# A change to a kernel

A Trainium2 kernel in raw Bass. Each change is traced through the code before it is run; then its result is given, and at the end why.

## The inputs

From the reference program:

~~~python
kernel_name = 'mk_metaformer_d2_conv_nchw384_1a81e6'
~~~

The reference program's inputs, by name, type and shape:

~~~text
x: float32 [4, 384, 32, 32]
L0_conv_x_proj_weight: float32 [4, 44, 384]
L0_conv_dt_projs_weight: float32 [4, 384, 12]
L0_conv_dt_projs_bias: float32 [4, 384]
L0_conv_A_logs: float32 [1536, 16]
L0_conv_Ds: float32 [1536]
L0_conv_ln_weight: float32 [384]
L0_conv_ln_bias: float32 [384]
L0_ffn_c_fc_1: float32 [1536, 32]
L0_ffn_c_fc_2: float32 [1, 12]
L0_ffn_c_proj_1: float32 [32, 1536]
L0_ffn_c_proj_2: float32 [12, 1]
L1_conv_in_proj_w: float32 [1536, 384]
L1_conv_conv_w: float32 [768, 4]
L1_conv_conv_b: float32 [768]
L1_conv_x_proj_w: float32 [56, 768]
L1_conv_dt_proj_w: float32 [768, 24]
L1_conv_dt_proj_b: float32 [768]
L1_conv_A_log: float32 [768, 16]
L1_conv_D: float32 [768]
L1_conv_out_proj_w: float32 [384, 768]
L1_conv_ln_gamma: float32 [384]
L1_conv_ln_beta: float32 [384]
L1_ffn_gate_w: float32 [384, 4]
L1_ffn_gate_b: float32 [4]
L1_ffn_w1: float32 [4, 384, 1536]
L1_ffn_b1: float32 [4, 1536]
L1_ffn_w2: float32 [4, 1536, 384]
L1_ffn_b2: float32 [4, 384]
~~~

## The kernel

This version passes the check below. Parts that the changes do not touch are left out, as marked.

~~~python
from contextlib import ExitStack
import numpy as np
import concourse.bass as bass
import concourse.mybir as mybir
ALU = mybir.AluOpType
ACT = mybir.ActivationFunctionType
AX = mybir.AxisListType
F32 = mybir.dt.float32
F32R = mybir.dt.float32r
BF16 = mybir.dt.bfloat16
EXP_LN, GELU, SILU = "natural_log_exp_and_others", "gelu_and_others", "silu_and_others"
P = 128
# ... lines 13 to 16 left out
HALF = 512
NH = L // HALF
N = 16
# ... lines 20 to 31 left out
E, HID = 4, 1536
HT = HID // P
SLICE = 3
SLICES = HT // SLICE
TT = L // P
# ... lines 37 to 66 left out
def load_weights(p, m, st, image):
    nc, io = p.nc, p.io
    with nc.Block() as block:
# ... lines 70 to 89 left out
        def _(eng):
            eng.memset(m.eps5[:, :], 1e-5).then_inc(st.own, 1)
            eng.memset(m.eps6[:, :], 1e-6).then_inc(st.own, 1)
            eng.wait_ge(st.small, 16 * 6)
            eng.tensor_scalar(m.minus_mean[:, :], m.mean_mat[:, :], -1.0, None, ALU.mult).then_inc(st.own, 1)
            eng.tensor_tensor(m.less_mean[:, :], m.ident[:, :], m.mean_mat[:, :], ALU.subtract).then_inc(st.own, 1)
            for kt in range(CT):
                a = VEC["c2"][0] + kt
                eng.tensor_scalar(m.kin[:, kt, :], m.kmask[:, kt, :], m.vec[:, a:a + 1], None,
                                  ALU.mult).then_inc(st.own, 1)
            eng.tensor_tensor(m.kout[0:2 * RANK, :], m.emask[0:2 * RANK, :], m.c2p[0:2 * RANK, :],
                              ALU.mult).then_inc(st.own, 1)
            eng.wait_ge(st.exped, 2)
            eng.tensor_scalar(m.A0[:, :], m.A0[:, :], -1.0, None, ALU.mult).then_inc(st.own, 1)
            eng.tensor_scalar(m.A1[:, :], m.A1[:, :], -1.0, None, ALU.mult).then_inc(st.own, 1)
            d = m.vec[:, VEC["D0"][0]:VEC["D0"][1]].rearrange("p (k t) -> p t k", t=CT)
            eng.tensor_reduce(m.Dsum[:, :], d, AX.X, ALU.add).then_inc(st.own, 1)
# ... lines 107 to 111 left out
def layer_norm(p, m, st, src, dst, sq, rstd, eps, loaded):
    nc, ps = p.nc, m.ps
    with nc.Block() as block:
# ... lines 115 to 118 left out
        def _(eng):
            for c in range(NH):
                eng.wait_ge(loaded[c], 16)
                for k in range(CT):
                    mm = eng.matmul(ps[:, c, :], m.mean_mat[:, :], src[:, k, cols(c)], start=k == 0, stop=k == CT - 1)
# ... lines 124 to 130 left out
        def _(eng):
            for c in range(NH):
                eng.wait_ge(st.mean, c + 1)
                for k in range(CT):
                    eng.tensor_tensor(dst[:, k, cols(c)], src[:, k, cols(c)], ps[:, c, :],
# ... lines 136 to 153 left out
def lane_scans(p, m, st, directions, lanes, rows, turn=None, load_ahead=None, norms=None):
    nc, ps, low = p.nc, m.ps, m.low
    STEPS = len(lanes) * N
    TILES = len(lanes) // len(directions)
    SLOTS, RING, CRING, BRING, HELD, LEAD, LAG = 2, 4, 4, 3, 4, 2, 3
# ... lines 159 to 172 left out
    prod = m.prods
# ... lines 174 to 177 left out
    def by_pool(s):
        return s % N not in OWN
    tensor_before = [0]
    pool_before = [0]
    for step in range(STEPS):
        tensor_before.append(tensor_before[-1] + by_tensor(step))
        pool_before.append(pool_before[-1] + by_pool(step))
    pool_drives = [step for step in range(STEPS) if not by_tensor(step)]
    def led(s):
        return s - tensor_before[s]
    def pooled(s):
        return pool_before[s]
    def own(s):
        return s - pool_before[s]
    add_order = [a for b in range(STEPS + LAG) for a in ([b - LAG] if b >= LAG and by_pool(b - LAG) else []) +
                 ([b] if b < STEPS and not by_pool(b) else [])]
    place = {a: k + 1 for k, a in enumerate(add_order)}
    own_steps = [step for step in range(STEPS) if not by_pool(step)]
    pool_steps = [step for step in range(STEPS) if by_pool(step)]
# ... lines 197 to 200 left out
    for d in range(len(directions)):
        begin = d * TILES * N - N + BUILD_AT if d else -2
# ... lines 203 to 210 left out
    def slot(s):
        return flat(2 + 2 * (s % SLOTS))
# ... lines 213 to 220 left out
    def fresh(i):
        return i < len(lanes) and i % TILES == 0
    def projects(i):
        return (i + 1) % TILES == TILES - 1 and i + 2 < len(lanes)
# ... lines 225 to 246 left out
    def vacated(eng, s):
        if s >= SLOTS:
            old = s - SLOTS
            if by_pool(old):
                eng.wait_ge(st.scanned, old + 1)
            else:
                eng.wait_ge(st.prod, own(old) + 1)
    with nc.Block() as block:
        @block.sync
        def _(eng):
# ... lines 257 to 268 left out
            def load_c(s):
                d = lanes[s // N].direction
                if s >= CRING:
                    old = s - CRING
                    if by_pool(old):
                        eng.wait_ge(st.pooled, pooled(old) + 1)
                    else:
                        eng.wait_ge(st.prod, own(old) + 1)
# ... lines 277 to 293 left out
            for s in range(STEPS):
# ... lines 295 to 297 left out
                if s + CRING < STEPS:
# ... lines 299 to 305 left out
                if load_ahead is not None and s == STEPS - N + 8:
                    eng.wait_ge(st.driven, tensor_before[STEPS - N + STATES[2] + 1])
# ... lines 308 to 313 left out
        def _(eng):
# ... lines 315 to 343 left out
            def project(i, c):
# ... lines 345 to 349 left out
                for k, src in enumerate(x.kts):
                    mm = eng.matmul(ps[0:BC + x.rank, WORK + c, :], x.wx(k), src[:, cols(c)], start=k == 0,
                                    stop=k == len(x.kts) - 1)
                mm.then_inc(st.projected, 1)
            def turn_b(d):
                if d:
                    eng.wait_ge(st.du_kept, d * TILES)
# ... lines 357 to 391 left out
            def add(s):
                i = s // N
                if by_pool(s):
                    src = m.held[pooled(s) % HELD]
                    eng.wait_ge(st.pooled, pooled(s) + 1)
                else:
                    src = prod
                    eng.wait_ge(st.prod, own(s) + 1)
# ... lines 400 to 404 left out
                for k in range(TT):
                    mm = eng.matmul(in_bank(0, k), src[:, block_of(k)], m.ident[:, :],
# ... lines 407 to 426 left out
            for s in range(STEPS + LAG):
                i, n = s // N, s % N
                if s + 1 < STEPS and by_tensor(s + 1):
                    drive(s + 1)
                if s >= LAG and by_pool(s - LAG):
                    add(s - LAG)
                if s >= STEPS:
# ... lines 434 to 436 left out
                if not by_pool(s):
# ... lines 438 to 454 left out
        def _(eng):
            eng.preload_act_table_set(EXP_LN)
            def take_centred(i, at):
# ... lines 458 to 461 left out
                eng.activation(centred[:, k, :], ps[:, WORK + at % 2, :], ACT.Copy).then_inc(norms.st.centred, 1)
# ... lines 463 to 473 left out
            def take_projection(i, c):
# ... lines 475 to 483 left out
                eng.activation(low[0:BC + x.rank, cols(c)], ps[0:BC + x.rank, WORK + c, :],
                               ACT.Copy).then_inc(st.low, 1)
            def keep_b(d):
                eng.wait_ge(st.b_turned, d + 1)
                eng.activation(m.b_turned[:, d % 2, :], ps[:, WORK + 1 if d else 0, 0:TT * N], ACT.Copy).then_inc(st.b_kept, 1)
            def build(d, n, half):
                if half == 0 and d:
                    eng.wait_ge(st.driven, tensor_before[(d * TILES - 1) * N + n + 1])
                eng.wait_ge(st.b_kept, d + 1)
                for k in range(half * TT // 2, (half + 1) * TT // 2):
                    ins = eng.activation(diagonal(n)[:, block_of(k)], m.ident[:, :], ACT.Copy, scale=scales(d, k, n))
                ins.then_inc(st.diagonal, 1)
            def keep_du(i):
# ... lines 497 to 499 left out
                eng.activation(m.du_turned[i % 2], flat(WORK), ACT.Copy).then_inc(st.du_kept, 1)
# ... lines 501 to 511 left out
            def decay(s):
# ... lines 513 to 516 left out
                if by_tensor(s):
                    if s >= RING:
                        eng.wait_ge(st.scanned, s - RING + 1)
                else:
                    to = slot(s)
# ... lines 522 to 524 left out
            def copy_sum(i):
# ... lines 526 to 528 left out
                eng.activation(m.du[:, i % 2, :], flat(0), ACT.Copy).then_inc(st.copied, 1)
# ... lines 530 to 537 left out
            for s in range(STEPS):
# ... lines 539 to 552 left out
                if turn is not None and n == 14 and i < CT:
                    u, ut = turn
                    eng.activation(ut[:, i, :].rearrange("p (w h) -> p w h", w=WW),
                                   u[:, i, :].rearrange("p (h w) -> p w h", w=WW), ACT.Copy).then_inc(st.turned, 1)
# ... lines 557 to 572 left out
        def _(eng):
# ... lines 574 to 577 left out
            def drive(s):
# ... lines 579 to 582 left out
                if s >= RING:
                    eng.wait_ge(st.scanned, s - RING + 1)
                eng.tensor_tensor(ring[s % RING], m.du[:, i % 2, :], m.B[j % BRING], ALU.mult).then_inc(st.dbu, 1)
            def weigh(s):
                h = m.held[pooled(s) % HELD]
                eng.wait_ge(st.c[s % CRING], 16 * (s // CRING + 1))
                eng.wait_ge(st.scanned, s + 1)
                eng.tensor_tensor(h, h, m.C[:, s % CRING, :], ALU.mult).then_inc(st.pooled, 1)
# ... lines 591 to 594 left out
            for s in range(STEPS + 1):
# ... lines 596 to 598 left out
                if s + LEAD < STEPS and not by_tensor(s + LEAD):
                    drive(s + LEAD)
                if s and by_pool(s - 1):
                    weigh(s - 1)
        @block.vector
        def _(eng):
# ... lines 605 to 611 left out
            def scan(s):
                flip = (lambda ap: ap[:, ::-1]) if lanes[s // N].reverse else (lambda ap: ap)
                eng.wait_ge(st.decay, s + 1)
                if by_tensor(s):
                    eng.wait_ge(st.driven, tensor_before[s + 1])
                    decays, drives = ring[s % RING], slot(s)
                else:
                    eng.wait_ge(st.dbu, led(s) + 1)
                    decays, drives = slot(s), ring[s % RING]
                to = slot(s)
                if by_pool(s):
                    if pooled(s) >= HELD:
                        eng.wait_ge(st.summed, place[pool_steps[pooled(s) - HELD]])
                    to = m.held[pooled(s) % HELD]
                eng.tensor_tensor_scan(flip(to), flip(decays), flip(drives), 0.0, ALU.mult, ALU.add).then_inc(st.scanned, 1)
            def weigh(s):
                eng.wait_ge(st.c[s % CRING], 16 * (s // CRING + 1))
                if own(s):
                    eng.wait_ge(st.summed, place[own_steps[own(s) - 1]])
                eng.wait_ge(st.scanned, s + 1)
                eng.tensor_tensor(prod, slot(s), m.C[:, s % CRING, :], ALU.mult).then_inc(st.prod, 1)
# ... lines 633 to 643 left out
            for s in range(STEPS):
                i, n = s // N, s % N
                scan(s)
                if not by_pool(s):
                    weigh(s)
                if ends_norm[i] is not None and n == variance_at(i) + BEHIND + 1:
                    normalize(i)
                if i and n == take_at(i):
                    take(i - 1)
                if n == delta_at(i) and i + 1 < len(lanes):
                    delta(i + 1)
            take(len(lanes) - 1)
def fused_scans(p, m, g, st, moved, directions, tiles, rows, guests, pattern, ending, out, following=None, turn=None, load_ahead=None,
                late=None, gates=None, products=None, inputs=None):
    nc, ps, low = p.nc, m.ps, m.low
    TILES = tiles
    GROUPS = [(d, c) for d, x in enumerate(directions) for c in ((1, 0) if x.reverse else (0, 1))]
    LANES = len(GROUPS) * TILES
    STEPS = LANES * N
    SLOTS, DRIVES, PRODS, HELD, BRING = 4, 3, 3, 3, 3
    PAIRS = N // 2
    PROJECT_AT, LOW_AT, STORE_AT = 11, 13, 15
    COPY_AT, BACK_AT, TAKE_AT, SUM_AT, DELTA_AT = 2, 4, 7, 8, 4
    SKIP_TAKE_AT = 9
    BEHIND = 2
    GATE_AT, PRODUCT_AT, OUT_AT, OUT_COPY_AT = 9, 6, 9, 11
    gated = range(1, TILES + 1) if products is not None else ()
    product_of = {TILES + 2 + f: f for f in range(CT)} if products is not None else {}
    INPUT_AT, INPUT_PLACE_AT, INPUT_TAKE_AT = 6, 9, 11
    input_lanes = sorted(inputs.at) if inputs is not None else []
    input_of = {i: k for k, i in enumerate(input_lanes)}
    input_done = {inputs.at[i]: k + 1 for k, i in enumerate(input_lanes)} if inputs is not None else {}
    TURN_AT, TURN_PLACE_AT, TURN_TAKE_AT = 11, 14, 15
    turned_of = {i: i for i in range(TT)} if late is not None else {}
    PAIR = QUARTER // P
    C_AT = {6: (0,), 8: (1,), 9: (2,), 11: (3,), 13: (4,), 15: (5,)}
    C_LATE = {1: (6,), 3: (7,)}
    PER = HT
    UNITS = len(guests) * E * PER
    HRING, WRING = 4, 2
    def by_pool(s):
        return s % N % 3 == 1
    FIRST_OF_TWO = (0, 2, 8, 11, 14)
    def weighed_late(s):
        return s % N in FIRST_OF_TWO
    LANE_POOL = sum(by_pool(n) for n in range(N))
    pool_steps = [s for s in range(STEPS) if by_pool(s)]
    own_steps = [s for s in range(STEPS) if not by_pool(s)]
    def pooled(s):
        return s // N * LANE_POOL + sum(by_pool(n) for n in range(s % N))
    def own(s):
        return s - pooled(s)
    lane_order = [a for b in range(N) for a in ([b - 1] if b and weighed_late(b - 1) else []) +
                  ([] if by_pool(b) or weighed_late(b) else [b]) +
                  ([b - BEHIND] if b >= BEHIND and by_pool(b - BEHIND) else [])]
    def added(s):
        return s // N * N + lane_order.index(s % N) + 1
    def group(s):
        return s // (TILES * N)
    def first_half(s):
# ... lines 704 to 713 stand in the diff
    def carry(s):
        return m.carry[:, s % (TILES * N):s % (TILES * N) + 1]
    def fresh(i):
        return i < LANES and i % TILES == 0
    def reverse(s):
        return directions[GROUPS[group(s)][0]].reverse
    def lane(i):
        d, c = GROUPS[i // TILES]
        return directions[d], i % TILES, c
    held = [m.held[:, b, :] for b in range(HELD)]
    prods = [m.prods[:, b, :] for b in range(PRODS)]
    def pair_at(v, part):
        i = v // len(pattern)
        return i * N + (ending if i == LANES - 1 else pattern)[v % len(pattern)][part]
    PAIRS_IN = UNITS // 2
    ups = {pair_at(v, 0) + k: 2 * v + k for v in range(PAIRS_IN) for k in range(2)}
    gelus = {pair_at(v, 1): v for v in range(PAIRS_IN)}
    downs = {pair_at(v, 2) + k: 2 * v + k for v in range(PAIRS_IN) for k in range(2)}
    evicts = {pair_at(v, 2) + 4: (v + 1) * 2 // PER - 1 for v in range(PAIRS_IN) if (v + 1) * 2 % PER == 0}
    LAST = max([STEPS] + [s + 7 for s in evicts])
    def chunk(k):
        return guests[k // E][0]
    def total(b):
        return ps[:, 5 + b, 0:C]
    def residual(t):
        return g.xt[:, t, :] if t < TT - PAIR else late.xt[:, t - TT + PAIR, :]
    def hidden(u):
        return ps[:, 7, u % 2 * QUARTER:(u % 2 + 1) * QUARTER]
    places = [("projection", 0), ("delta", 0)]
    for step in range(STEPS):
        if fresh(step // N + 2) and step % N == PROJECT_AT:
            places.append(("projection", step // N + 2))
        if step // N + 1 < LANES and step % N == DELTA_AT:
            places.append(("delta", step // N + 1))
        if step // N and step % N == SUM_AT:
            places.append(("sum", step // N - 1))
        if step // N in product_of and step % N == OUT_AT:
            places.append(("out", product_of[step // N]))
        if step // N in input_of and step % N == INPUT_PLACE_AT:
            places.append(("input", input_of[step // N]))
        if step // N in turned_of and step % N == TURN_PLACE_AT:
            places.append(("residual", turned_of[step // N]))
        places.append(("step", step))
    places.append(("sum", LANES - 1))
    place_of = {what: at for at, what in enumerate(places)}
    def bank(what, k):
        return ps[:, 1 + place_of[what, k] % SLOTS, :]
# ... lines 761 to 767 stand in the diff
    def vacated(eng, what, k):
        if place_of[what, k] < SLOTS:
            return
        before, b = places[place_of[what, k] - SLOTS]
        if before == "projection":
            eng.wait_ge(st.low, b // TILES + 1)
        elif before == "delta":
            eng.wait_ge(st.delta, b + 1)
        elif before == "sum":
            eng.wait_ge(st.taken, b + 1)
        elif before == "out":
            eng.wait_ge(st.out_taken, b + 1)
        elif before == "input":
            eng.wait_ge(st.input_taken, b + 1)
        elif before == "residual":
            eng.wait_ge(st.x_taken, b + 1)
        elif by_pool(b):
            eng.wait_ge(st.scanned, b + 1)
# ... lines 786 to 792 stand in the diff
            def store_rows(t):
                eng.wait_ge(st.low, t + 1)
                eng.dma_start(rows[t % 2], low[0:BC, :]).then_inc(st.stored, 16)
            def load_b(b):
                s = 2 * b
                t = group(s)
                if b >= BRING:
                    eng.wait_ge(st.dbu, s - 2 * BRING + 2)
                if s % N == 0:
                    eng.wait_ge(st.stored, 16 * (t + 1))
                pair = rows[t % 2, s % N:s % N + 2, :].rearrange("(o r) l -> o (r l)", o=1)
                eng.dma_start(m.B[b % BRING], pair.to_broadcast([P, L])).then_inc(st.b[b % BRING], 16)
            def load_c(t, q):
                if t:
                    old = (t * TILES - 1) * N + 2 * q + 2
                    eng.wait_ge(st.prod, own(old))
                    eng.wait_ge(st.pooled, pooled(old))
                eng.wait_ge(st.stored, 16 * (t + 1))
                pair = rows[t % 2, N + 2 * q:N + 2 * q + 2, :].rearrange("(o r) l -> o (r l)", o=1)
                eng.dma_start(m.C[:, 2 * q:2 * q + 2, :].rearrange("p r l -> p (r l)"),
                              pair.to_broadcast([P, L])).then_inc(st.c[q], 16)
            def load_w1(w):
                e, t = w * SLICE // PER % E, w * SLICE % PER
                if w >= WRING:
                    eng.wait_ge(st.hidden, (w - WRING + 1) * SLICE)
                eng.dma_start(g.w1[:, w % WRING, :, :],
                              p.io["w1"][:, e, :, t * P:(t + SLICE) * P]).then_inc(st.w1[w % WRING], 16)
            def load_w2(w):
                e, t = w * SLICE // PER % E, w * SLICE % PER
                if w >= WRING:
                    eng.wait_ge(st.down, (w - WRING + 1) * SLICE)
                eng.dma_start(g.w2[:, w % WRING, :, :],
                              p.io["w2"][:, e, t:t + SLICE, :]).then_inc(st.w2[w % WRING], 16)
            def load_input(k):
                f, _ = inputs.at[input_lanes[k]]
                if k:
                    eng.wait_ge(st.input, k)
                eng.dma_start(inputs.w[:, :, :], p.io["w_in"][:, :, DI + f * P:DI + (f + 1) * P]).then_inc(st.w_input, 16)
            def exchange(q):
                here, there = (slice(v.start // P, v.stop // P) for v in guests[q])
                eng.wait_ge(st.evicted, (q + 1) * E * PAIR)
                eng.dma_start(out.rearrange("p k l -> p (k l)").rearrange("p (t c) -> p t c", c=C)[:, there, :],
                              g.xt[:, here, :]).then_inc(moved.sent, 16)
            if late is not None:
                load_c(0, 0)
                load_c(0, 1)
                load_b(2)
            if guests:
                load_w1(0)
            p.clear_last(eng, st)
            for s in range(LAST + 8):
                i, n = s // N, s % N
                t = i // TILES
                if s < STEPS:
                    if n % 2 == 1 and s // 2 + BRING < STEPS // 2:
# ... lines 848 to 867 left out
                    if fresh(i + 2) and n == STORE_AT:
                        store_rows((i + 2) // TILES)
# ... lines 870 to 890 left out
        def _(eng):
            def project(i, half):
                x, _, c = lane(i)
                if half == 0 and x.turned:
                    eng.wait_ge(st.turned, TILES)
# ... lines 896 to 904 left out
            def dt_product(i):
                x, j, c = lane(i)
                eng.wait_ge(st.low, i // TILES + 1)
# ... lines 908 to 911 left out
            def add(s):
                i, n = s // N, s % N
                if by_pool(s):
                    src = held[pooled(s) % HELD]
                    eng.wait_ge(st.pooled, pooled(s) + 1)
                else:
                    src = prods[own(s) % PRODS]
                    eng.wait_ge(st.prod, own(s) + 1)
                if n == 0 and i:
                    eng.wait_ge(st.copied, i)
                for k in range(HALF // P):
                    at = slice(k * P, (k + 1) * P)
                    mm = eng.matmul(ps[:, 0, at], src[:, at], m.ident[:, :], start=n == 0 and k == 0,
                                    stop=added(s) == (i + 1) * N, is_transpose=True, skip_group_check=True)
                mm.then_inc(st.summed, 1)
            def product(f, half):
                if half == 0:
                    eng.wait_ge(st.ahead, 16)
                    eng.wait_ge(st.gated, TILES)
                    vacated(eng, "out", f)
                for k in range(half * CT, (half + 1) * CT):
                    mm = eng.matmul(bank("out", f), products.w[:, k, f * P:(f + 1) * P], products.z[:, k, cols(0)],
                                    start=k == 0, stop=k == TILES - 1, skip_group_check=True)
# ... lines 935 to 981 left out
                    eng.wait_ge(st.w2[w % WRING], 16 * (w // WRING + 1))
                if u % PER == 0 and k:
                    eng.wait_ge(st.evicted, k * PAIR)
                eng.wait_ge(st.gelu, u + 1)
                for b in range(PAIR):
                    mm = eng.matmul(total(b), g.h[:, u % HRING, b * P:(b + 1) * P], g.w2[:, w % WRING, t, :],
                                    start=u % PER == 0, stop=u % PER == PER - 1, skip_group_check=True)
                mm.then_inc(st.down, 1)
            for s in range(LAST):
                i, n = s // N, s % N
                if s in ups and n == 0:
                    up(ups[s])
                if s < STEPS:
                    if n and weighed_late(s - 1):
                        add(s - 1)
                    if not by_pool(s) and not weighed_late(s):
                        add(s)
                    if n >= BEHIND and by_pool(s - BEHIND):
                        add(s - BEHIND)
                    if i and n == BACK_AT:
                        back(i - 1)
                    if i in product_of and n in (PRODUCT_AT, PRODUCT_AT + 1):
                        product(product_of[i], n - PRODUCT_AT)
                    if i in input_of and n == INPUT_AT:
                        gate_product(input_of[i])
                    if fresh(i + 2) and n in (PROJECT_AT - 3, PROJECT_AT - 2):
                        project(i + 2, n - PROJECT_AT + 3)
                    if i + 1 < LANES and n == DELTA_AT - 3:
                        dt_product(i + 1)
                    if i in turned_of and n == TURN_AT:
                        turn_residual(turned_of[i])
                if s == STEPS - 1:
                    back(LANES - 1)
                if s in ups and n:
                    up(ups[s])
                if s in downs:
                    down(downs[s])
        @block.scalar
        def _(eng):
            eng.preload_act_table_set(EXP_LN)
            def take_projection(i):
                x, _, _ = lane(i)
                eng.wait_ge(st.projected, i // TILES + 1)
                eng.wait_ge(st.dt, i)
                eng.wait_ge(st.stored, 16 * (i // TILES))
                eng.activation(low[0:BC + x.rank, :], bank("projection", i)[0:BC + x.rank, :], ACT.Copy).then_inc(st.low, 1)
            def magnitude(i):
                eng.wait_ge(st.dt, i + 1)
                if i >= 2:
                    eng.wait_ge(st.dbu, (i - 1) * N)
                eng.activation(m.du[i % 2], bank("delta", i), ACT.Abs).then_inc(st.magnitude, 1)
            def exp_of(i):
                eng.wait_ge(st.magnitude, i + 1)
                eng.activation(m.du[i % 2], m.du[i % 2], ACT.Exp, scale=-1.0).then_inc(st.exped, 1)
            def log_of(i):
# ... lines 1037 to 1044 stand in the diff
                    eng.wait_ge(st.delta, i + 1)
                vacated(eng, "step", s)
                x, j, _ = lane(i)
                eng.activation(slot(s), m.delta[i % 2], ACT.Exp, scale=x.A(j, n)).then_inc(st.decay, 1)
            def copy_out(f):
                eng.wait_ge(st.out, f + 1)
                eng.activation(products.y[:, f, cols(0)], bank("out", f), ACT.Copy).then_inc(st.out_taken, 1)
            def take_residual(t):
                eng.wait_ge(st.x_turned, t + 1)
                eng.activation(residual(t), bank("residual", t)[:, 0:C], ACT.Copy).then_inc(st.x_taken, 1)
            def take_gate(q):
                f, c = inputs.at[input_lanes[q]]
                eng.preload_act_table_set(SILU)
                eng.wait_ge(st.input, q + 1)
                eng.activation(inputs.z[:, f, cols(c)], bank("input", q), ACT.Silu).then_inc(st.input_taken, 1)
                if q == 0:
                    for to, src in inputs.silus:
                        eng.activation(to, src, ACT.Silu).then_inc(st.late_silu, 1)
                eng.preload_act_table_set(EXP_LN)
            def copy_sum(i):
                eng.wait_ge(st.summed, (i + 1) * N)
                if i:
                    eng.wait_ge(st.back, i)
                eng.activation(m.turned_sum, ps[:, 0, :], ACT.Copy).then_inc(st.copied, 1)
            def make_diagonal(i):
                x, j, _ = lane(i)
                if x.skip is not None:
                    if i:
                        eng.wait_ge(st.back, i)
                    eng.activation(m.diagonal[:, :], m.ident[:, :], ACT.Identity, scale=x.skip(j)).then_inc(st.diagonal, 1)
            def take_skipped(i):
                x, j, c = lane(i)
                if x.skip is not None:
                    eng.wait_ge(st.back, i + 1)
                    eng.activation(x.kts[j][:, cols(c)], bank("sum", i), ACT.Copy).then_inc(st.taken, 1)
            def gelu(u):
                b = VEC["b1"][0] + u // PER % E * HT + u % PER
                eng.wait_ge(st.hidden, u - u % 2 + 2)
                if u >= HRING:
                    eng.wait_ge(st.down, u - HRING + 1)
                eng.activation(g.h[:, u % HRING, :], hidden(u), ACT.Gelu,
                               bias=m.vec[:, b:b + 1]).then_inc(st.gelu, 1)
            for s in range(LAST):
                i, n = s // N, s % N
                for b in keeps.get(s, ()):
                    keep(b)
                if s < STEPS:
                    decay(s)
                    if i and n == COPY_AT:
                        copy_sum(i - 1)
                        make_diagonal(i - 1)
                    if i and n == SKIP_TAKE_AT:
                        take_skipped(i - 1)
                    if i in product_of and n == OUT_COPY_AT:
                        copy_out(product_of[i])
                    if i in input_of and n == INPUT_TAKE_AT:
                        take_gate(input_of[i])
                    if i in turned_of and n == TURN_TAKE_AT:
                        take_residual(turned_of[i])
                    if turn is not None and n == 14 and i < TILES:
                        u, ut = turn
                        eng.activation(ut[:, i, :].rearrange("p (w h) -> p w h", w=WW),
                                       u[:, i, :].rearrange("p (h w) -> p w h", w=WW),
                                       ACT.Copy).then_inc(st.turned, 1)
                    if fresh(i + 2) and n == LOW_AT:
                        take_projection(i + 2)
                    if i + 1 < LANES and n == DELTA_AT + 1:
                        magnitude(i + 1)
                        exp_of(i + 1)
                        log_of(i + 1)
                if s == STEPS - 1:
                    copy_sum(LANES - 1)
                    make_diagonal(LANES - 1)
                    take_skipped(LANES - 1)
                if s in gelus:
                    gelu(2 * gelus[s])
                    gelu(2 * gelus[s] + 1)
                    eng.preload_act_table_set(EXP_LN)
        @block.gpsimd
        def _(eng):
            def du(i):
                x, j, c = lane(i)
                eng.wait_ge(st.delta, i + 1)
                if inputs is not None and i >= TILES:
                    eng.wait_ge(st.late_silu, len(inputs.silus))
                eng.tensor_tensor(m.du[i % 2], m.delta[i % 2], x.kts[j][:, cols(c)],
                                  ALU.mult).then_inc(st.du, 1)
            def drive(s):
                i, n = s // N, s % N
                b = s // 2
                if n == 0:
                    eng.wait_ge(st.du, i + 1)
                eng.wait_ge(st.b[b % BRING], 16 * (b // BRING + 1))
                if s >= DRIVES:
                    eng.wait_ge(st.scanned, s - DRIVES + 1)
                eng.tensor_tensor(m.dBu[:, s % DRIVES, :], m.du[i % 2], m.B[b % BRING][:, cols(s % 2)],
                                  ALU.mult).then_inc(st.dbu, 1)
            def weigh(s):
                h = held[pooled(s) % HELD]
# ... lines 1144 to 1151 stand in the diff
                eng.tensor_copy(late.un[:, :, :], g.un[:, :, rest]).then_inc(st.aside, 1)
            for s in range(STEPS):
                i, n = s // N, s % N
                drive(s)
                if n >= BEHIND and by_pool(s - BEHIND):
                    weigh(s - BEHIND)
                if n == 8 and i + 1 < LANES:
                    du(i + 1)
        @block.vector
        def _(eng):
            def delta(i):
                eng.wait_ge(st.logged, i + 1)
                if i >= 2:
                    eng.wait_ge(st.decay, (i - 1) * N)
                    eng.wait_ge(st.du, i - 1)
                eng.scalar_tensor_tensor(out=m.delta[i % 2], in0=bank("delta", i), scalar=0.0, in1=m.du[i % 2],
                                         op0=ALU.max, op1=ALU.add).then_inc(st.delta, 1)
            def scan(s):
                flip = (lambda ap: ap[:, ::-1]) if reverse(s) else (lambda ap: ap)
                eng.wait_ge(st.decay, s + 1)
# ... lines 1172 to 1182 stand in the diff
                        eng.wait_ge(st.summed, added(pool_steps[pooled(s) - HELD]))
                    to = held[pooled(s) % HELD]
                eng.tensor_tensor_scan(flip(to), flip(slot(s)), flip(m.dBu[:, s % DRIVES, :]), initial,
                                       ALU.mult, ALU.add).then_inc(st.scanned, 1)
            def weigh(s):
                n = s % N
                eng.wait_ge(st.c[n // 2], 16 * (group(s) + 1))
                if own(s) >= PRODS:
                    eng.wait_ge(st.summed, added(own_steps[own(s) - PRODS]))
                eng.wait_ge(st.scanned, s + 1)
                eng.tensor_tensor(prods[own(s) % PRODS], slot(s), m.C[:, n, :], ALU.mult).then_inc(st.prod, 1)
            def take(i):
                x, j, c = lane(i)
                if x.skip is not None:
                    return
                eng.wait_ge(st.back, i + 1)
                if i >= TILES:
                    eng.wait_ge(st.taken, i - TILES + 1)
                x.take(eng, j, c, bank("sum", i)).then_inc(st.taken, 1)
            def gate(k):
                eng.wait_ge(st.taken, k + 1)
                if (k, 0) in input_done:
                    eng.wait_ge(st.input_taken, input_done[k, 0])
                eng.tensor_tensor(products.z[:, k, cols(0)], products.z[:, k, cols(0)], products.y[:, k, cols(0)],
                                  ALU.mult).then_inc(st.gated, 1)
            def evict(k):
                e, (here, there) = k % E, guests[k // E]
                eng.wait_ge(st.down, (k + 1) * PER)
                if late is not None and e == 0:
                    eng.wait_ge(st.x_taken, here.stop // P)
                if k:
                    eng.wait_ge(st.evicted, k * PAIR)
                for b in range(PAIR):
                    t, w = here.start // P + b, there.start // P + b
                    eng.scalar_tensor_tensor(out=g.xt[:, t, :], in0=total(b), scalar=g.weights[:, e, w:w + 1],
                                             in1=g.xt[:, t, :], op0=ALU.mult, op1=ALU.add).then_inc(st.evicted, 1)
            for s in range(LAST):
                i, n = s // N, s % N
                if s < STEPS:
                    scan(s)
                    if i + 1 < LANES and n == DELTA_AT + 1:
                        delta(i + 1)
                    if n and weighed_late(s - 1):
                        weigh(s - 1)
                    if not by_pool(s) and not weighed_late(s):
                        weigh(s)
                    if n == TAKE_AT and i:
                        take(i - 1)
                    if i in gated and n == GATE_AT:
                        gate(i - 1)
                if s == STEPS - 1:
                    take(LANES - 1)
                if s in evicts:
                    evict(evicts[s])
def to_experts(p, m, st, r_norm, u_norm, w_out, y, z, u, un, following, r, gates, first, done, sent=None):
# ... lines 1238 to 1240 left out
    sq, rstd, h, x = m.prod, m.Cb[:, 0, :], m.h, m.x
# ... lines 1242 to 1246 left out
    with nc.Block() as block:
# ... lines 1248 to 1265 left out
        def _(eng):
# ... lines 1267 to 1275 left out
            def mean(norm, src, b, q):
                if norm is r_norm and q < done:
                    src = y
# ... lines 1279 to 1284 left out
                for k in range(CT):
                    mm = eng.matmul(bank(b, q), m.mean_mat[:, :], src[:, k, PARTS[q]], start=k == 0, stop=k == CT - 1)
# ... lines 1287 to 1336 left out
        def _(eng):
            eng.preload_act_table_set(EXP_LN)
            def copy(q, f):
                eng.wait_ge(st.product, (q - done) * CT + f + 1)
                eng.activation(h[:, f, PARTS[q]], bank(f, q), ACT.Copy).then_inc(st.copied, 1)
# ... lines 1342 to 1382 left out
            eng.activation(first.low[0:BC + R0, :], ps[0:BC + R0, 0, :], ACT.Copy).then_inc(first.st.low, 1)
# ... lines 1384 to 1396 left out
            eng.activation(r.turned[0:E * TT, :], ps[0:E * TT, 2, 0:P], ACT.Copy).then_inc(st.taken, 1)
# ... lines 1398 to 1405 left out
        def _(eng):
# ... lines 1407 to 1417 left out
            def centre(norm, src, dst, b, q):
                eng.wait_ge(norm.mean, q + 1)
                for k in range(CT):
                    eng.tensor_tensor(dst[:, k, PARTS[q]], src[:, k, PARTS[q]], bank(b, q),
# ... lines 1422 to 1434 left out
            def best_two():
# ... lines 1436 to 1444 left out
                for e in range(E):
                    mine = pr[:, :, e:e + 1].to_broadcast([P, TT, E])
                    if e:
                        eng.tensor_tensor(r.over[:, e, :, 0:e], pr[:, :, 0:e], mine[:, :, 0:e],
                                          ALU.is_ge).then_inc(st.compared, 1)
                    if e < E - 1:
                        eng.tensor_tensor(r.over[:, e, :, e:E - 1], pr[:, :, e + 1:E], mine[:, :, e + 1:E],
# ... lines 1452 to 1489 left out
def between_scans(p, m, st, t, ys, xin, z, moved=None, first=None):
# ... lines 1491 to 1494 left out
    UNITS = NH * FT
# ... lines 1496 to 1502 left out
    rstd, sq = m.Cb[:, 0, :], m.prod
# ... lines 1504 to 1512 left out
    def acc(f, c):
        return m.prod[:, f % 3, cols(c)]
    def out_bank(r):
        return ps[:, OUTS[r % len(OUTS)], :]
    with nc.Block() as block:
# ... lines 1518 to 1559 left out
        def _(eng):
            def mean(q):
                src, c = norm_of(q)[0], q % NH
# ... lines 1563 to 1566 left out
                for k in range(CT):
                    mm = eng.matmul(ps[:, MEAN[q], :], m.mean_mat[:, :], src[:, k, cols(c)], start=k == 0, stop=k == CT - 1)
# ... lines 1569 to 1663 left out
        def _(eng):
# ... lines 1665 to 1687 left out
            def high(c):
                eng.wait_ge(st.normed, THIRD + c + 1)
                eng.activation(t.u_hi[:, :, cols(c)], normed(c), ACT.Copy).then_inc(st.high, 1)
            def take(c, f):
# ... lines 1692 to 1696 left out
                eng.activation(t.xs[:, n % XRING, TAPS - 1:], out_bank(r), ACT.Copy).then_inc(st.copied, 1)
                if c:
                    eng.wait_ge(st.halo, f + 1)
                else:
                    eng.wait_ge(st.zeros, 1)
                    eng.activation(t.halo[:, 1, f, :], out_bank(r)[:, HALF - TAPS + 1:], ACT.Copy).then_inc(st.halo, 1)
                eng.activation(t.xs[:, n % XRING, 0:TAPS - 1], t.halo[:, c, f, :], ACT.Copy).then_inc(st.copied, 1)
# ... lines 1704 to 1739 left out
            for n in range(NH * DT1):
# ... lines 1741 to 1750 left out
                if first is not None and n == DT1 + 1:
                    eng.wait_ge(first.st.ones, 1)
                    eng.wait_ge(first.st.projected, 1)
                    eng.activation(first.low[0:BC + R1, :], ps[0:BC + R1, 7, :], ACT.Copy).then_inc(first.st.low, 1)
# ... lines 1755 to 1769 left out
        def _(eng):
            def centre(q):
                (src, dst), c = norm_of(q), q % NH
                eng.wait_ge(st.mean, q + 1)
                for k in range(CT):
                    eng.tensor_tensor(dst[:, k, cols(c)], src[:, k, cols(c)], ps[:, MEAN[q], :],
# ... lines 1776 to 1848 left out
def to_last_experts(p, m, g, st, r_norm, u_norm, moe, w_out, y, z, un, done, sent):
# ... lines 1850 to 1852 left out
    sq, rstd, h, x = m.prod, m.Cb[:, 0, :], m.h, m.x
# ... lines 1854 to 1856 left out
    with nc.Block() as block:
# ... lines 1858 to 1864 left out
        def _(eng):
# ... lines 1866 to 1874 left out
            def mean(norm, src, b, q):
                if norm is r_norm and q < done:
                    src = y
# ... lines 1878 to 1883 left out
                for k in range(CT):
                    mm = eng.matmul(bank(b, q), m.mean_mat[:, :], src[:, k, PARTS[q]], start=k == 0, stop=k == CT - 1)
# ... lines 1886 to 1925 left out
        def _(eng):
            eng.preload_act_table_set(EXP_LN)
            def copy(q, f):
                eng.wait_ge(st.product, (q - done) * CT + f + 1)
                eng.activation(h[:, f, PARTS[q]], bank(f, q), ACT.Copy).then_inc(st.copied, 1)
# ... lines 1931 to 1941 left out
            def high(q):
# ... lines 1943 to 1946 left out
                eng.activation(g.u_hi[:, :, PARTS[q]], un[:, :, PARTS[q]], ACT.Copy).then_inc(moe.u_high, 1)
# ... lines 1948 to 1986 left out
        def _(eng):
# ... lines 1988 to 1991 left out
            def centre(norm, src, dst, b, q):
                eng.wait_ge(norm.mean, q + 1)
                for k in range(CT):
                    eng.tensor_tensor(dst[:, k, PARTS[q]], src[:, k, PARTS[q]], bank(b, q),
# ... lines 1996 to 2038 left out
def expert_slice(p, g, st, eng, i):
    e, s, slot = i // SLICES, i % SLICES, i % 2
    w = SLICE * P
    eng.dma_start(g.raw1[:, slot, :, :], p.io["w1"][:, e, :, s * w:(s + 1) * w]).then_inc(st.got[slot], 16)
    eng.dma_start(g.raw2[:, slot, :, :], p.io["w2"][:, e, s * SLICE:(s + 1) * SLICE, :]).then_inc(st.got[slot], 16)
def low_weights(g, st, eng, i):
    slot = i % 2
    eng.wait_ge(st.high, 2 * i + 2)
    eng.wait_ge(st.got[slot], 32 * (i // 2 + 1))
    for raw, hi, lo in ((g.raw1, g.w1_hi, g.w1_lo), (g.raw2, g.w2_hi, g.w2_lo)):
        if i >= 2:
            eng.wait_ge(st.down, (i - 1) * SLICE * NH)
        eng.tensor_tensor(lo[:, slot, :, :], raw[:, slot, :, :], hi[:, slot, :, :].bitcast(F32),
# ... lines 2052 to 2060 left out
def experts(p, m, g, st, image, out):
    nc, ps = p.nc, m.ps
    UNITS = SLICE * NH
    ALL = E * SLICES * UNITS
    RING = 3
    FIRST_ROW = 12
    ROWS = E * NH
    LEAD = 1
# ... lines 2069 to 2071 left out
        eng.matmul(out_ap, w_hi, x_hi, start=start, stop=False, skip_group_check=True)
        eng.matmul(out_ap, w_hi, x_lo, start=False, stop=False, skip_group_check=True)
        return eng.matmul(out_ap, w_lo, x_hi, start=False, stop=stop, skip_group_check=True)
    with nc.Block() as block:
# ... lines 2076 to 2089 left out
        def _(eng):
# ... lines 2091 to 2099 left out
            def high(i):
                slot = i % 2
                eng.wait_ge(st.got[slot], 32 * (i // 2 + 1))
                for raw, hi in ((g.raw1, g.w1_hi), (g.raw2, g.w2_hi)):
# ... lines 2104 to 2106 left out
                    eng.activation(hi[:, slot, :, :], raw[:, slot, :, :], ACT.Copy).then_inc(st.high, 1)
# ... lines 2108 to 2214 left out
        def _(eng):
# ... lines 2216 to 2223 left out
            def up(i, v):
                slot, u = i % 2, i * UNITS + v
# ... lines 2226 to 2234 left out
                for k in range(CT):
                    w = slice(t * P, (t + 1) * P)
                    mm = passes(eng, ps[:, 6 + u % 2, :], g.w1_hi[:, slot, k, w], g.w1_lo[:, slot, k, w],
                                g.u_hi[:, k, cols(c)], g.u_lo[:, k, cols(c)], k == 0, k == CT - 1)
                mm.then_inc(st.hidden, 1)
            def down(i, v):
                e, s, slot, u = i // SLICES, i % SLICES, i % 2, i * UNITS + v
# ... lines 2242 to 2245 left out
                for f in range(CT):
                    w = slice(f * P, (f + 1) * P)
                    mm = passes(eng, ps[:, 2 * f + c, :], g.w2_hi[:, slot, t, w], g.w2_lo[:, slot, t, w],
# ... lines 2249 to 2264 left out
def build(nc, io, out, rows, half_rows, normed, gates):
    with ExitStack() as ctx:
        p = Program(nc, io)
        banks = ctx.enter_context(nc.psum_tensor("banks", [P, 8, HALF], F32))
# ... lines 2269 to 2277 left out
        s_load = stage("load", "small", "alog", "big", "own", "exped")
# ... lines 2279 to 2282 left out
        s_scan = stage("scan", "projected", "ones", "low", "stored", "dt", "magnitude", "exped", "logged", "delta", "du",
                       "turned", "kept", "kept_held", "decay", "dbu", "scanned", "prod", "pooled", "summed", "copied",
# ... lines 2285 to 2307 left out
        with ExitStack() as conv:
            m = Named(ps=banks, **resident, **tensors(nc, conv, [
                    ("h", [P, CT, L], F32),
                    ("prod", [P, CT, L], F32),
# ... lines 2312 to 2320 left out
            def scan_tensors(stack, name):
# ... lines 2322 to 2325 left out
                return Named(m, low=lane[:, 0:2, :].rearrange("p a n -> p (a n)"), ring=[m.h[:, 0, :], m.h[:, 1, :]] + [named["more"][:, k, :] for k in range(2)],
                             held=[m.h[:, 2, :], m.prod[:, 1, :], m.prod[:, 2, :], named["more"][:, 2, :]], prods=m.prod[:, 0, :],
                             B=[m.Bb[:, 0, :], m.Bb[:, 1, :], named["more"][:, 3, :]], du_turned=[m.Cb[:, 0, :], m.Cb[:, 1, :]],
                             b_turned=lane[:, 2, 0:2 * TT * N].rearrange("p (d k) -> p d k", d=2), **named)
            def first_image():
# ... lines 2331 to 2338 left out
                layer_norm(p, m, s_norm[0], m.x, u, m.prod, rstd, m.eps6, loaded=s_image.loaded)
# ... lines 2340 to 2342 left out
                for d, (k, take) in enumerate(order):
                    src = ut if k % 2 else u
                    directions.append(Named(kts=[src[:, t, :] for t in range(CT)],
                                            wx=lambda t, k=k: m.w0x[:, k, t, :], rank=R0, turned=k % 2 == 1))
                    for j in range(CT):
                        lanes.append(Named(direction=d, u=src[:, j, :], A=m.A0, a_at=k * N * CT + j,
# ... lines 2349 to 2354 left out
            def half_scan_tensors(stack, name, rows_C=None):
# ... lines 2356 to 2361 left out
                named = dict(low=low_0, C=rows_C, carry=named["carry"], delta=[delta_0, named["delta"][:, :]],
                             du=[du_0, named["du"][:, :]])
                return Named(m, B=[m.Bb[:, 0, :], m.Bb[:, 1, :], m.Cb[:, 0, :]],
                             dBu=m.h[:, 0:2, :].rearrange("p a (b n) -> p (a b) n", n=HALF)[:, 0:3, :],
                             held=m.h[:, 1:3, :].rearrange("p a (b n) -> p (a b) n", n=HALF)[:, 1:4, :],
                             prods=m.prod[:, 0:2, :].rearrange("p a (b n) -> p (a b) n", n=HALF)[:, 0:3, :],
                             turned_sum=m.prod[:, 1, cols(1)], **named)
# ... lines 2369 to 2431 left out
            def shared_scans(name, late, before, following, u_halves, rows_C):
                with ExitStack() as scans:
# ... lines 2434 to 2446 left out
                    with ExitStack() as ring:
                        w_z = tensors(nc, ring, [(f"w_z_{name}", [P, CT, P], F32)])[f"w_z_{name}"]
                        left = [(f, c) for c in range(NH) for f in range(DT1) if f not in EARLY_GATES[c]]
                        inputs = Named(w=w_z, u=u_halves, z=z, silus=[(xin[:, f, cols(1)], m.prod[:, f % 3, cols(1)]) for f in LATE_SILUS], at=dict(zip((0, 1, 2, 5, 6, 7), left)))
# ... lines 2451 to 2482 left out
            def image(name, late, out, following):
                with ExitStack() as kept:
                    made = tensors(nc, kept, [(f"xt_{name}", [P, TT - QUARTER // P, C], F32), (f"gates_{name}", [E, L], F32),
# ... lines 2486 to 2523 left out
def kernel(**inputs):
# ... lines 2525 to 2546 left out
    block = np.arange(C)[:, None] // KR == np.arange(RANK)[None]
    arrays = {
        "x": np.concatenate([a["x"], a["x"][:1]]).reshape(B + 1, CT, P, L).transpose(0, 2, 1, 3),
        "ident": np.eye(P, dtype=np.float32),
        "mean_mat": np.full((P, P), 1.0 / C, np.float32),
# ... lines 2552 to 2584 left out
~~~

## The check

Each version is built for the chip and then run in the instruction-level simulator with its race detector on. The run must end, and the outputs must be finite and agree with the reference within bounds. A version can fail by a data race, a semaphore race, a deadlock, NaN or inf, wrong values, a read of memory that it has not written, or a refusal by the build. The simulator fills memory that was never written with NaN and refuses most reads of bytes that still belong to an earlier tile.

## Change 1, to the kernel above

~~~diff
--- before.py
+++ after.py
@@ -704,10 +704,7 @@
         return group(s) % 2 == 0
     def kept(s):
         block = TILES * N
-        full, at = s // (2 * block), min(s % (2 * block), block)
-        both = full * block + at
-        theirs = full * TILES * LANE_POOL + pooled(at)
-        return both - theirs, theirs
+        return s // (2 * block) * block + min(s % (2 * block), block)
     def last_state(s, src):
         at = 0 if reverse(s) else HALF - 1
         return src[:, at:at + 1]
@@ -761,7 +758,7 @@
     def slot(s):
         return bank("step", s)
     keeps = {}
-    for b in own_steps:
+    for b in range(STEPS):
         if first_half(b):
             until = place_of["step", b] + SLOTS
             keeps.setdefault(max(s for s in range(b, b + SLOTS + 1) if place_of["step", s] <= until), []).append(b)
@@ -786,7 +783,7 @@
         else:
             eng.wait_ge(st.prod, own(b) + 1)
             if first_half(b):
-                eng.wait_ge(st.kept, kept(b + 1)[0])
+                eng.wait_ge(st.kept, kept(b + 1))
     with nc.Block() as block:
         @block.sync
         def _(eng):
@@ -1037,8 +1034,13 @@
                 eng.wait_ge(st.exped, i + 1)
                 eng.activation(m.du[i % 2], m.du[i % 2], ACT.Ln, bias=1.0).then_inc(st.logged, 1)
             def keep(s):
-                eng.wait_ge(st.prod, own(s) + 1)
-                eng.activation(carry(s), last_state(s, slot(s)), ACT.Copy).then_inc(st.kept, 1)
+                if by_pool(s):
+                    eng.wait_ge(st.scanned, s + 1)
+                    src = held[pooled(s) % HELD]
+                else:
+                    eng.wait_ge(st.prod, own(s) + 1)
+                    src = slot(s)
+                eng.activation(carry(s), last_state(s, src), ACT.Copy).then_inc(st.kept, 1)
             def decay(s):
                 i, n = s // N, s % N
                 if n == 0:
@@ -1144,8 +1146,7 @@
                 eng.wait_ge(st.c[s % N // 2], 16 * (group(s) + 1))
                 eng.wait_ge(st.scanned, s + 1)
                 if first_half(s):
-                    eng.tensor_copy(carry(s), last_state(s, h)).then_inc(st.kept_held, 1)
-                    eng.wait_ge(st.kept_held, kept(s + 1)[1])
+                    eng.wait_ge(st.kept, kept(s + 1))
                 eng.tensor_tensor(h, h, m.C[:, s % N, :], ALU.mult).then_inc(st.pooled, 1)
             if late is not None:
                 rest = slice(L - QUARTER, L)
@@ -1172,11 +1173,7 @@
                 eng.wait_ge(st.dbu, s + 1)
                 to, initial = slot(s), 0.0
                 if not first_half(s):
-                    mine, theirs = kept(s - TILES * N + 1)
-                    if by_pool(s):
-                        eng.wait_ge(st.kept_held, theirs)
-                    else:
-                        eng.wait_ge(st.kept, mine)
+                    eng.wait_ge(st.kept, kept(s - TILES * N + 1))
                     initial = carry(s)
                 if by_pool(s):
                     if pooled(s) >= HELD:
~~~

### Trace

1. Hunks in order.
 - `kept(s)` returns one count instead of a pair.
 - `keeps` ranges over all first-half steps, not only `own_steps`.
 - `vacated` waits `st.kept >= kept(b + 1)`.
 - `keep(s)` on the scalar engine gains a pool branch: wait `st.scanned`, read `held[...]`, write `carry(s)`.
 - gpsimd `weigh` loses its copy into `carry` and its `kept_held` increment and wait, and waits on `st.kept`.
 - The second-half vector scan waits on `st.kept` alone.

2. Count. Let block = TILES*N. `kept(s)` gives the number of first-half steps below s. kept(1)=1, kept(block)=block, kept(block+5)=block, and kept(2*block+3)=block+3. Step b is kept once the count is kept(b+1), provided keeps run in order of b. The key is the largest s with `place_of["step", s] <= until`, and `until` grows with b, so keys never decrease. Each list is appended in order of b. One engine alone increments `st.kept`, so the count names a definite set.

3. Range of the keys. Does `place_of["step", s]` ever miss? b is first-half only, and `GROUPS` holds two groups per direction, so a second half follows the last b. b+4 stays below STEPS and every key is inside `range(LAST)`.

4. Races on `held`. The scan writes `held[pooled(s) % 3]`. `keep` waits `scanned >= s+1` and reads column 0 or 511. gpsimd `weigh` overwrites `held` in place after `eng.wait_ge(st.kept, kept(s + 1))`, whose count includes this keep. The next scan into that buffer waits `st.summed` for the add that follows the weigh. Both orders run through completion semaphores.

5. Races on `carry`. The second-half scan at s waits `kept(s - TILES*N + 1)`. At s=block that is 1, at s=block+1 (pool) it is 2, and at s=2*block-1 it is block. Each covers the column read. Overwriting happens at step 2*block+x, by a keep that waits for `scanned` or `prod` of that step. The old reader is an earlier vector scan, which the later scan's `st.scanned` count covers. The removed gpsimd copy was the other writer of these columns. All of them are now written by scalar under the same name, so no NaN column is left.

6. Slots. For an own step, `vacated` still demands `prod` and the keep. For a pool step it demands `scanned` only. Does the pool keep touch the slot? No, `src = held[...]`, so `scanned` is enough. An SBUF-to-SBUF Copy of [128,1] on scalar is legal, as is the PSUM source for own steps.

7. Deadlock, basic chain. gpsimd at iteration b+2 has issued `drive(b+2)` and now waits in `weigh(b)` for keep(b). Scalar runs that at K(b), at most b+4, before `decay(K)`. The decays before it have places below place(b)+4, so they vacate places before b. Example b=4, i>0: places 4,5,6,7,sum give K=7; decays 5 and 6 come first. They need only older scans, prods and keeps. `drive(b+3)`, which gpsimd withholds, is needed for none of these.

8. Does older `prod` need the blocked `pooled(b)`? Vector `weigh(12)` waits for added(8), three own steps back (11, 9, 8). PE's `add(8)` at n=9 is preceded by `add(4)` but not by `add(7)` or `add(10)`. `weigh(9)` needs added(5). For n=0 the wait is added(12) of the previous lane, which stands ahead of `add(10)`. Each requirement lies on an older step.

9. Lane edge. `copy_sum(i-1)` at scalar n=2 waits for all 16 adds, including pool step 13, whose weigh now needs keep(13). K(13)=17 (n=1 of the next lane), or 16 with a residual place. Keeps open the iteration, so it runs before `copy_sum` at 18. For the last lane the group is a second half and has no keep.

10. Middle of a lane: PE waiting while scalar must advance.
 - The delta place at n=4 reuses the bank of step 0, kept at K=3. Scalar passes n=2 on the previous lane's adds, which PE issued before `dt_product` at n=1.
 - The sum place at n=8 follows step 4 by four, so its bank needs scanned(4). `drive(4)` stands behind `weigh(1)` on gpsimd, needing keep(1) at K=4; scalar gets there through decays 2, 3 and `copy_sum`, with no need of the current `back`. Where `back` waits is left out, but this closes even if it waits there.
 - The input place at 9 (i>0) reuses step 6: keep(6) at K=8. PE has passed `add(4)`, whose keep is at 7.

11. Scalar waiting for PE while PE waits for a later keep. `take_projection` at n=13 needs `project`, at PE n=9 at the latest, behind `add(7)`, whose keep is at 10. `magnitude` at n=5 needs PE n=1, behind add(13) of the previous lane. `take_gate` at 11 needs PE n=6, behind keep(4) at 7 or 8. `take_residual` at 15 needs PE n=11, behind keep(7); `add(10)` comes only at n=12. If PE's residual waits on a projection's `low`, scalar 13 first does keep(10), which waits scanned(10); that needs drive(10), behind keep(7), and added(1). Closed.

12. `gelu` waits `st.hidden` for a pair whose second `up` stands at PE iteration a+1, behind a possible pool add of a-1 with its keep at scalar a+3 at the latest. A gelu at scalar a+2 or earlier could therefore close a cycle. `pattern` and `ending` are left out, so the spacing cannot be checked. The other printed PE-to-scalar pairs (1 to 5, 9 to 13, 7 to 11, 11 to 15, 6 to 11) leave at least four steps, and scalar runs up to four slots ahead. An equal spacing would be safe. This remains the open risk.

13. Leftovers. `kept_held` stays a named semaphore with no increment and no wait. No printed line still indexes `kept(...)`.

14. Weighing. Values are unchanged, the orders on `held`, `carry` and the banks are complete, and no cycle follows from the printed lines. The riskiest new access is scalar's read of `held`, closed by `eng.wait_ge(st.kept, kept(s + 1))` before the in-place multiply. The forecast is a pass, with deadlock through the unseen guest pattern as the main alternative.

Verdict before the run: it passes the check (chance of passing: 83 in 100).

### Result

The version passed the check.

## Why change 1 passed

A near version failed with a data race:

~~~text
PsumBankConflict: PSUM bank conflict (core 0): DVE READ(banks) and the earlier Activation READ(banks) both use PSUM bank 3, partitions 0-31, and nothing orders them: the earlier instruction is Activation instruction #956 and engine DVE is only synchronized with Activation instructions through #954.
Prior Instruction I-16265 : ACT Activation wait:S[scan_scanned]>=1 out=[dt.float32@half_carry_a0_set:[[96, 128], [1, 1]]] in=[dt.float32@banks_set+2047:[[4096, 128], [1, 1]], 0, 1, 0] func=ActivationFunctionType.Copy  update:S[scan_kept]++1
[cut]
~~~

From that version to this one:

~~~diff
--- before.py
+++ after.py
@@ -1035,6 +1035,10 @@
                 eng.activation(m.du[i % 2], m.du[i % 2], ACT.Ln, bias=1.0).then_inc(st.logged, 1)
             def keep(s):
-                eng.wait_ge(st.scanned, s + 1)
-                src = held[pooled(s) % HELD] if by_pool(s) else slot(s)
+                if by_pool(s):
+                    eng.wait_ge(st.scanned, s + 1)
+                    src = held[pooled(s) % HELD]
+                else:
+                    eng.wait_ge(st.prod, own(s) + 1)
+                    src = slot(s)
                 eng.activation(carry(s), last_state(s, src), ACT.Copy).then_inc(st.kept, 1)
             def decay(s):
~~~

The easiest place to break is the own-step branch of `keep`. It makes the scalar engine read one column of a PSUM bank that the vector engine's `weigh` also reads through `slot(s)`. The deciding rule is in the message and in the Trainium skill's PSUM page: two engines on one bank and quadrant need an order between them, two reads included.

This version keeps that order with `eng.wait_ge(st.prod, own(s) + 1)`. The multiply that reads the bank carries the `st.prod` increment, so it has finished before the copy starts. Later users of the bank wait in `vacated` for both `st.prod` and `st.kept`.

The near version waited only for `st.scanned`. Its message shows `S[scan_scanned]>=1` and source `banks_set+2047`, and 3 × 512 + 511 = 2047. That is the last column of bank 3, which is `slot(0)`: places 0 and 1 are the projection and the delta, so step 0 has place 2 and bank 1 + 2 = 3. The scan had finished, but nothing ordered the copy with the following vector read, likely `weigh(0)`; the message prints only the Activation instruction.

Pool steps need only `st.scanned`: their source is `held` in SBUF, and the in-place multiply waits at `eng.wait_ge(st.kept, kept(s + 1))`.

On a chip. No chip run of this version is shown, and a pass in the simulator leaves that open.

The trace in hindsight. The forecast was right. Steps 4 to 6 carried it: the orders on `held`, on `carry` and on bank reuse stand in the code. The read of `slot(s)` by `keep` beside the read by the vector `weigh` was never tested. Step 6 uses the `prod` wait only for reuse of the bank, so the claim in step 14 that orders on "the banks are complete" is true but not derived, and its riskiest access is the wrong one.

Step 12 is false in "leave at least four steps": `copy_sum` waits for adds issued by PE at n=15 and runs at n=2 of the next lane, three steps later. Step 9 had closed that case, with keep(13) at step 17 or 16, before 18.

Step 12 left the gelu spacing open because `pattern` and `ending` are not printed; the run showed no deadlock there. Step 10's `back` and input waits also lay in left-out lines.

To carry over. When a copy of a PSUM value moves to or stays on another engine, check that its wait covers the other engine's last read of that bank (or that this read waits for the copy) as well as the write that produced the value.
